# A change to a kernel

A Trainium2 kernel in Tile for eight cores. Each change is traced through the code before it is run; then its result is given, and at the end why.

## The inputs

From the reference program:

~~~python
kernel_name = 'mk_perceiver_d1_seqx_r2_7561ce'
~~~

The reference program's inputs, by name, type and shape, before any split over the cores:

~~~text
x: bfloat16 [2, 128, 512]
ctx_1024: bfloat16 [2, 2048, 512]
L0_xattn_Wq: bfloat16 [512, 512]
L0_xattn_bq: bfloat16 [512]
L0_xattn_Wk: bfloat16 [512, 512]
L0_xattn_bk: bfloat16 [512]
L0_xattn_Wv: bfloat16 [512, 512]
L0_xattn_bv: bfloat16 [512]
L0_xattn_Wo: bfloat16 [512, 512]
L0_xattn_bo: bfloat16 [512]
L0_attn_W_Q: bfloat16 [512, 512]
L0_attn_W_K: bfloat16 [512, 512]
L0_attn_W_V: bfloat16 [512, 512]
L0_ffn_W_r: bfloat16 [512, 512]
L0_ffn_W_k: bfloat16 [512, 512]
L0_ffn_W_v: bfloat16 [512, 512]
L0_ffn_mu_r: bfloat16 [512]
L0_ffn_mu_k: bfloat16 [512]
~~~

## The kernel

This version passes the check below.

~~~python
import numpy as np
import ml_dtypes
import concourse.bass as bass
import concourse.tile as tile
from concourse import mybir
ALU = mybir.AluOpType
ACT = mybir.ActivationFunctionType
AX = mybir.AxisListType
ET = mybir.EngineType
BF = mybir.dt.bfloat16
F32 = mybir.dt.float32
I32 = mybir.dt.int32
RG = [list(range(8))]
SCALE = float(1.0 / np.sqrt(32.0))
EPS = 1e-5
SAFE = 36.0
TW = ("L0_attn_W_Q", "L0_attn_W_K", "L0_attn_W_V", "L0_ffn_W_r", "L0_ffn_W_k", "L0_ffn_W_v")
VECS = ("L0_xattn_bq", "L0_xattn_bk", "L0_xattn_bv", "L0_xattn_bo", "L0_ffn_mu_r", "L0_ffn_mu_k")
def input_shard_spec():
    spec = {w: (("core_b", "hbm"), "core_a") for w in TW}
    spec["ctx_1024"] = ("core_a", ("core_b", "hbm"), None)
    return spec
def _const_tables():
    n = np.arange(128)
    ident = (n[:, None] == n[None, :]).astype(np.float32)
    b, j, p8 = n // 32, (n // 8) % 4, n % 8
    perm = (n[:, None] == (j * 32 + b * 8 + p8)[None, :]).astype(np.float32)
    negm = np.where(n[:, None] % 8 == n[None, :] % 8, 0.0, -30000.0).astype(np.float32)
    blk = (n[:, None] // 32 == np.arange(4)[None, :]).astype(np.float32)
    big = np.concatenate([ident, blk, perm, negm], axis=1).astype(ml_dtypes.bfloat16)
    hal = np.ones((8, 128, 1), np.float32)
    hal[0] = 0.0
    return big, hal
def kernel(tc, ins, outs):
    nc = tc.nc
    out = outs[0]
    big_np, hal_np = _const_tables()
    c_big = nc.inline_tensor(big_np, name="c_big")
    c_hal = nc.inline_tensor(hal_np, name="c_hal")
    with (
        tc.sbuf_pool(name="sb", bufs=1) as sb,
        tc.psum_pool(name="ps", bufs=1) as ps,
        tc.manual_schedule(),
    ):
        def one(tag, name, dt=F32):
            return ps.tile([128, 512] if dt == F32 else [128, 1024], dt, name=name, tag=tag)
        def tl(shape, name, dt=BF, **kw):
            return sb.tile(shape, dt, name=name, **kw)
        junk = tl([128, 512], "junk")
        nc.vector.memset(junk[:], 0.0)
        xb = tl([128, 512], "xb")
        ctxT = tl([128, 4, 512], "ctxT")
        wq = tl([128, 4, 512], "wq")
        wk = tl([128, 4, 512], "wk")
        wv = tl([128, 4, 512], "wv")
        wo = tl([128, 4, 512], "wo")
        w6 = tl([128, 3, 2, 128], "w6")
        wrk = tl([128, 2, 2, 128], "wrk")
        w5 = tl([128, 5, 2, 128], "w5")
        veca = tl([8, 128], "veca")
        vecb = tl([12, 128], "vecb")
        ib = tl([128, 132], "ib")
        pn = tl([128, 256], "pn")
        hal = tl([128, 1], "hal", F32)
        xo = tl([32, 512], "xo")
        def w4(name, lo, hi):
            return ins[name].rearrange("(k p) f -> p k f", p=128)[:, :, lo:hi]
        for h in range(2):
            nc.sync.dma_start_transpose(
                out=ctxT[:, 2 * h : 2 * h + 2, :], in_=ins["ctx_1024"][0][:, 256 * h : 256 * h + 256]
            )
        pid_a = nc.scalar.partition_id()
        nc.scalar.dma_start(
            out=xb[:], in_=ins["x"][bass.ds(pid_a // 4, 1), :, :].rearrange("a q f -> q (a f)")
        )
        def vec_load(i, eng):
            dst = veca[4 * i : 4 * i + 4, :] if i < 2 else vecb[4 * i - 8 : 4 * i - 4, :]
            eng.dma_start(out=dst, in_=ins[VECS[i]].rearrange("(a f) -> a f", a=4))
        vec_load(1, nc.scalar)
        vec_load(0, nc.scalar)
        nc.scalar.preload_act_table_set("natural_log_exp_and_others")
        nc.gpsimd.dma_start(out=ib[:], in_=c_big[:, 0:132])
        nc.gpsimd.dma_start(out=wk[:, :, 0:256], in_=w4("L0_xattn_Wk", 0, 256))
        nc.gpsimd.dma_start(out=wq[:, :, 0:256], in_=w4("L0_xattn_Wq", 0, 256))
        nc.gpsimd.dma_start(out=wk[:, :, 256:512], in_=w4("L0_xattn_Wk", 256, 512))
        nc.gpsimd.dma_start(out=wq[:, :, 256:512], in_=w4("L0_xattn_Wq", 256, 512))
        nc.gpsimd.dma_start(out=wv[:], in_=w4("L0_xattn_Wv", 0, 512))
        nc.gpsimd.dma_start(out=wo[:], in_=w4("L0_xattn_Wo", 0, 512))
        for i in (2, 3):
            vec_load(i, nc.gpsimd)
        for i, w in enumerate(TW):
            nc.sync.dma_start_transpose(
                out=w6[:, i] if i < 3 else wrk[:, i - 3] if i < 5 else w5[:, 4], in_=ins[w][:, :]
            )
        pid_sp = nc.sync.partition_id()
        for i in range(2):
            nc.sync.dma_start(
                out=vecb[8 + 2 * i : 10 + 2 * i, :],
                in_=ins[VECS[4 + i]][bass.ds((pid_sp // 4) * 256, 256)].rearrange("(a f) -> a f", a=2),
            )
        nc.sync.dma_start(out=pn[:], in_=c_big[:, 132:388])
        for a in range(2):
            nc.sync.dma_start(out=xo[16 * a : 16 * a + 16, :], in_=ins["x"][a, bass.ds(pid_sp * 16, 16), :])
        nc.sync.dma_start(out=hal[:], in_=c_hal[bass.ds(pid_sp, 1), :, :].rearrange("a p f -> p (a f)"))
        ident = ib[:, 0:128]
        blk = ib[:, 128:132]
        perm = pn[:, 0:128]
        negm = pn[:, 128:256]
        ones = tl([128, 128], "ones")
        onem = tl([128, 128], "onem")
        onec = tl([128, 1], "onec", F32)
        ism = tl([128, 32], "ism")
        nc.gpsimd.memset(ones[:], 1.0)
        nc.gpsimd.memset(onem[:], 1.0 / 512.0)
        nc.gpsimd.memset(onec[:], 1.0)
        mhalf = tl([128, 32], "mhalf", F32)
        nc.gpsimd.memset(mhalf[:], -0.5)
        epsc = tl([128, 1], "epsc", F32)
        nc.vector.memset(epsc[:], EPS)
        pid_v = nc.vector.partition_id()
        prev = (pid_v + 7) % 8
        wt = tl([128, 8, 16, 128], "wt")
        rcv = tl([128, 8, 128], "rcv")
        hrc = tl([128, 8, 10], "hrc")
        fin = [tl([16, 8, 4, 128], "fin%d" % a) for a in range(2)]
        t = one("B0", "warm")
        for i in range(8):
            nc.tensor.matmul(t[:], lhsT=junk[:, 0:128], rhs=junk[:], start=True, stop=True)
        st = tl([128, 6], "st", F32)
        mv = tl([128, 2], "mv", F32)
        lv = tl([128, 1], "lv", F32)
        rs = tl([128, 1], "rs", F32)
        xn = tl([128, 512], "xn")
        vcol = tl([128, 20], "vcol", F32)
        bqs = tl([128, 4], "bqs", F32)
        bq, bk, bo = vcol[:, 0:4], vcol[:, 4:8], vcol[:, 12:16]
        kT = tl([128, 4, 512], "kT")
        qT = tl([128, 4, 128], "qT")
        qr = tl([128, 4, 128], "qr")
        qa = tl([128, 4, 128], "qa")
        xnT = tl([128, 4, 128], "xnT")
        kmx = tl([128, 4], "kmx", F32)
        kbl = tl([128, 4, 4], "kbl")
        viob = tl([128, 4], "viob")
        vjk = tl([128, 4, 4], "vjk")
        cnt = tl([128, 4], "cnt", F32)
        safe = tl([128, 4], "safe", F32)
        pts = [tl([128, 4, 4, 128], "pt%d" % g) for g in range(4)]
        v = tl([128, 4, 4, 128], "v")
        snd = tl([128, 8, 2, 4, 16], "snd")
        hsnd = tl([128, 10], "hsnd")
        bvb = tl([128, 4], "bvb")
        mur, muk = vcol[:, 16:18], vcol[:, 18:20]
        kt_ = {}
        tbl = []
        qt_ = {}
        vt_ = {}
        sc = {}
        def kproj(m, lo=0, hi=4):
            if m not in kt_:
                kt_[m] = one(("S0", "S1", "S2", "B1")[m], "k%d" % m)
            for k in range(lo, hi):
                nc.tensor.matmul(
                    kt_[m][:],
                    lhsT=wk[:, k, m * 128 : (m + 1) * 128],
                    rhs=ctxT[:, k, :],
                    start=(k == 0),
                    stop=(k == 3),
                )
        def kevac(m, eng):
            if eng == "a":
                nc.scalar.activation(kT[:, m], kt_[m][:], ACT.Identity, bias=bk[:, m : m + 1])
            else:
                nc.vector.tensor_scalar(kT[:, m], kt_[m][:], bk[:, m : m + 1], None, ALU.add)
        def kmax(m):
            nc.vector.tensor_reduce(
                kmx[:, m : m + 1], kT[:, m], axis=AX.X, op=ALU.max, apply_absolute_value=True
            )
        def kblk(m):
            nc.vector.tensor_scalar(kbl[:, m], blk, kmx[:, m : m + 1], None, ALU.mult)
        def qproj(m):
            if m < 3:
                qt_[m] = one(("B2", "B1", "B2")[m], "q%d" % m)
            else:
                qt_[3] = qt_[2][:, 128:256]
            for k in range(4):
                nc.tensor.matmul(
                    qt_[m][:, 0:128],
                    lhsT=wq[:, k, m * 128 : (m + 1) * 128],
                    rhs=xnT[:, k, :],
                    start=(k == 0),
                    stop=(k == 3),
                )
        def qevac_a(m):
            nc.scalar.activation(qr[:, m], qt_[m][:, 0:128], ACT.Identity, bias=bqs[:, m : m + 1], scale=SCALE)
        def qevac2(m):
            nc.vector.scalar_tensor_tensor(
                qr[:, m : m + 2],
                qt_[m][:, 0:256].rearrange("p (m q) -> p m q", m=2),
                SCALE,
                bqs[:, m : m + 2].unsqueeze(2).to_broadcast([128, 2, 128]),
                ALU.mult,
                ALU.add,
            )
        def qabs_a(m):
            nc.scalar.activation(qa[:, m], qt_[m][:, 0:128], ACT.Abs, bias=bqs[:, m : m + 1], scale=SCALE)
        def qabs2(m, n=1):
            nc.vector.scalar_tensor_tensor(
                qa[:, m : m + n], qr[:, m : m + n], -1.0, qr[:, m : m + n], ALU.mult, ALU.max
            )
        def qgate(m, n=1):
            nc.vector.tensor_scalar(qT[:, m : m + n], qr[:, m : m + n], safe[:, m : m + 1], None, ALU.mult)
        def bound(g):
            nc.tensor.matmul(
                tb[:, 4 * g : 4 * g + 4], lhsT=qa[:, g, :], rhs=kbl[:, g, :], start=True, stop=True
            )
        def viol(g):
            nc.vector.tensor_scalar(
                vjk[:, g], tb[:, 4 * g : 4 * g + 4], SAFE, 0.0, ALU.is_gt, ALU.max, accum_out=viob[:, g : g + 1]
            )
        def gate(g):
            nc.tensor.matmul(tb[:, 16 + g : 17 + g], lhsT=ones[:], rhs=viob[:, g : g + 1], start=True, stop=True)
        def safeg(g):
            nc.vector.tensor_scalar(safe[:, g : g + 1], tb[:, 16 + g : 17 + g], 0.5, None, ALU.is_lt)
        def scores(g, lo=0, hi=4):
            if lo == 0:
                tags = (
                    ("S3", "S4", "S0", "S1"),
                    ("S2", "S3", "B2", "S4"),
                    ("S2", "S3", "B1", "B2"),
                    ("S2", "S3", "B1", "S1"),
                )[g]
                sc[g] = [one(tags[j], "s%d%d" % (g, j)) for j in range(4)]
            for kt in range(lo, hi):
                for j in range(4):
                    nc.tensor.matmul(
                        sc[g][j][:, kt * 128 : (kt + 1) * 128],
                        lhsT=kT[32 * j : 32 * j + 32, g, kt * 128 : (kt + 1) * 128],
                        rhs=(qT if g else qr)[32 * j : 32 * j + 32, g, :],
                        start=True,
                        stop=True,
                    )
        def expo(g):
            for j in range(4):
                nc.scalar.activation(
                    pts[g][:, j].rearrange("p k q -> p (k q)"),
                    sc[g][j][:],
                    ACT.Exp,
                    scale=1.0 if g else safe[:, 0:1],
                )
        def vproj(g, lo=0, hi=4):
            if lo == 0:
                vt_[g] = one(("S0", "S1", "S0", "B2")[g], "v%d" % g)
            for kt in range(lo, hi):
                for k in range(4):
                    nc.tensor.matmul(
                        vt_[g][:, kt * 128 : (kt + 1) * 128],
                        lhsT=ctxT[:, k, kt * 128 : (kt + 1) * 128],
                        rhs=wv[:, k, g * 128 : (g + 1) * 128],
                        start=(k == 0),
                        stop=(k == 3),
                    )
        def vevac(g, eng="v"):
            (nc.vector.tensor_copy if eng == "v" else nc.scalar.copy)(v[:, g].rearrange("p k d -> p (k d)"), vt_[g][:])
        def pv(g, z, dst):
            for kt in range(4):
                for j in range(4):
                    nc.tensor.matmul(
                        dst[32 * j : 32 * j + 32, :],
                        lhsT=ones[:, 0:32] if z else v[:, g, kt, 32 * j : 32 * j + 32],
                        rhs=pts[g][:, j, kt, :],
                        start=(kt == 0),
                        stop=(kt == 3),
                    )
        nc.vector.bn_stats(st[:], xb[:])
        nc.vector.bn_aggr(mv[:], st[:])
        nc.scalar.activation(lv[:], mv[:, 1:2], ACT.Ln, bias=epsc[:])
        nc.scalar.activation(rs[:], lv[:], ACT.Exp, scale=-0.5)
        kproj(0, 0, 2)
        kproj(1, 0, 1)
        kproj(0, 2, 4)
        nc.vector.tensor_scalar(xn[:], xb[:], mv[:, 0:1], rs[:], ALU.subtract, ALU.mult)
        t = one("B1", "pxt", BF)
        for k in range(4):
            nc.tensor.transpose(t[:, k * 128 : (k + 1) * 128], xn[:, k * 128 : (k + 1) * 128], ident)
        t_ = one("B0", "pveca", BF)
        nc.tensor.transpose(t_[:, 0:8], veca[:, :], ident[0:8, 0:8])
        nc.vector.tensor_copy(vcol[:, 0:8], t_[:, 0:8])
        kproj(1, 1, 4)
        nc.scalar.copy(xnT[:].rearrange("p a b -> p (a b)"), t[:, 0:512])
        kevac(0, "v")
        nc.vector.tensor_scalar(bqs[:], bq, SCALE, None, ALU.mult)
        kevac(1, "a")
        kmax(0)
        kblk(0)
        qproj(0)
        qproj(1)
        qevac_a(0)
        qabs_a(0)
        qevac_a(1)
        qabs_a(1)
        kmax(1)
        kproj(2)
        tb = one("B0", "tb")
        bound(0)
        viol(0)
        scores(0)
        kevac(2, "a")
        kblk(1)
        qproj(2)
        gate(0)
        safeg(0)
        expo(0)
        bound(1)
        viol(1)
        qproj(3)
        kproj(3, 0, 1)
        gate(1)
        safeg(1)
        qgate(1)
        kproj(3, 1, 4)
        qevac2(2)
        qabs2(2, 2)
        kmax(2)
        kblk(2)
        kevac(3, "v")
        scores(1)
        expo(1)
        vproj(0)
        bound(2)
        viol(2)
        vproj(1, 0, 2)
        gate(2)
        safeg(2)
        qgate(2)
        vproj(1, 2, 4)
        nc.tensor.matmul(tb[:, 32:44], lhsT=vecb[:], rhs=ident[0:12, 0:12], start=True, stop=True)
        vevac(0, "a")
        nc.vector.tensor_copy(vcol[:, 8:20], tb[:, 32:44])
        kmax(3)
        kblk(3)
        scores(2)
        expo(2)
        def pvevac(g):
            nc.vector.tensor_copy(
                snd[:, :, :, g, :], pvt[g][:, 0:256].rearrange("p (z s q) -> p s z q", z=2, s=8)
            )
        pvt = {}
        def pvg(g):
            pvt[g] = one(("S4", "S4", "S0")[g], "pv%d" % g)
            pv(g, 1, pvt[g][:, 128:256])
            pv(g, 0, pvt[g][:, 0:128])
        pvg(0)
        bound(3)
        viol(3)
        vevac(1)
        vproj(2, 0, 2)
        gate(3)
        safeg(3)
        qgate(3)
        pvevac(0)
        vproj(2, 2, 4)
        scores(3)
        expo(3)
        vevac(2)
        with tc.collective(
            replica_groups=RG, shared_outs=[wt[:], rcv[:], hrc[:], fin[0][:], fin[1][:]], sems=6
        ) as cc:
            s_w0, s_a, s_w1, s_h, s_f0, s_f1 = cc.sems
            def wbcast(h):
                dst = wt[:, :, 0:6, :] if h == 0 else wt[:, :, 6:16, :]
                src = w6 if h == 0 else w5
                inc = cc.remote_dma_broadcast_einops(
                    dst,
                    src[:].rearrange("p w k d -> p (w k) d"),
                    remote_sem=(s_w0, s_w1)[h],
                    repeat="R p w f -> S p R w f",
                )
                cc.wait_inc((s_w0, s_w1)[h], inc, acquire=[dst])
            wbcast(0)
            for i, mu in ((0, muk), (1, mur)):
                for kk in range(2):
                    nc.gpsimd.tensor_scalar(
                        w5[:, 2 * i, kk, :], wrk[:, 1 - i, kk, :], mu[:, kk : kk + 1], None, ALU.mult
                    )
                nc.gpsimd.tensor_tensor(w5[:, 2 * i + 1], wrk[:, 1 - i], w5[:, 2 * i], ALU.subtract)
            vproj(3)
            pvg(1)
            vevac(3)
            pvevac(1)
            nc.vector.tensor_copy(bvb[:], vcol[:, 8:12])
            pvg(2)
            pvevac(2)
            def woT(k, m):
                return wo[:, k, m * 128 : (m + 1) * 128]
            pz3 = one("S2", "pz3")
            pv(3, 1, pz3[:, 0:128])
            nc.scalar.copy(snd[:, :, 1, 3, :], pz3[:, 0:128].rearrange("p (s q) -> p s q", s=8))
            po3 = one("S3", "po3")
            pv(3, 0, po3[:, 0:128])
            nc.vector.tensor_copy(snd[:, :, 0, 3, :], po3[:, 0:128].rearrange("p (s q) -> p s q", s=8))
            def one(tag, name, dt=F32):
                tag = {"T": "S1", "P2": "S3", "P1": "S4", "B0": "B1", "B1": "B2", "X": "S2"}.get(tag, tag)
                return ps.tile([128, 512] if dt == F32 else [128, 1024], dt, name=name, tag=tag)
            inc_a = cc.remote_dma_broadcast_einops(
                rcv[:],
                snd[:].rearrange("p s z g q -> p s (z g q)"),
                remote_sem=s_a,
                rearrange="R p S f -> S p R f",
            )
            cc.wait_inc(s_a, inc_a, acquire=[rcv[:]])
            wbcast(1)
            def wtl(w):
                return lambda k, m: wt[:, 4 * (k // 2) + m, 2 * w + k % 2, :]
            def mm44(dst, lhs, rhs, start, stop=True):
                for m in range(4):
                    for k in range(4):
                        nc.tensor.matmul(
                            dst[:, m * 32 : (m + 1) * 32],
                            lhsT=lhs(k, m),
                            rhs=rhs[:, k],
                            start=start and k == 0,
                            stop=stop and k == 3 and (start or m == 3),
                        )
            def qkv(dst, lhs, cols, first=True, stop=True):
                lo, hi = cols
                for k in range(4):
                    for j in range(4):
                        nc.tensor.matmul(
                            dst[32 * j : 32 * j + 32, lo * 128 : hi * 128],
                            lhsT=lhs(k),
                            rhs=wt[:, 4 * (k // 2) : 4 * (k // 2) + 4, 0:6, 32 * j : 32 * j + 32].rearrange(
                                "p m (w kk) d -> p kk w m d", kk=2
                            )[:, k % 2, lo:hi],
                            start=(first and k == 0),
                            stop=(stop and k == 3),
                        )
            keep = one("S0", "keep")
            def spin(*cols):
                for n in cols:
                    nc.tensor.matmul(keep[:, 0:n], lhsT=junk[:, 0:128], rhs=junk[:, 0:n], start=True, stop=True)
            t = one("S1", "pbv")
            for m in range(4):
                for k in range(4):
                    nc.tensor.matmul(
                        t[:, m : m + 1], lhsT=woT(k, m), rhs=bvb[:, k : k + 1], start=(k == 0), stop=(k == 3)
                    )
            for k in range(4):
                nc.tensor.matmul(
                    t[:, 32 + k * 32 : 64 + k * 32],
                    lhsT=xo[:, k * 128 : (k + 1) * 128],
                    rhs=ident[0:32, 0:32],
                    start=True,
                    stop=True,
                )
            bsum = tl([128, 4], "bsum", F32)
            nc.vector.tensor_tensor(bsum[:], t[:, 0:4], bo, ALU.add)
            xpb = tl([128, 4, 32], "xpb", F32)
            nc.vector.tensor_tensor(
                xpb[:],
                t[:, 32:160].rearrange("p (a b) -> p a b", a=4),
                bsum[:].unsqueeze(2).to_broadcast([128, 4, 32]),
                ALU.add,
            )
            xhi = tl([128, 128], "xhi")
            xlo = tl([128, 128], "xlo")
            xpf = xpb[:].rearrange("p a b -> p (a b)")
            nc.vector.tensor_copy(xhi[:], xpf)
            nc.vector.tensor_tensor(xlo[:], xpf, xhi[:], ALU.subtract)
            wsn = tl([128, 384], "wsn")
            t = one("B0", "pws")
            qkv(t, lambda k: ones[:, 0:32], (0, 3))
            nc.scalar.activation(wsn[:], t[:, 0:384], ACT.Copy, scale=-1.0 / 32.0)
            nc.vector.memset(hsnd[:, 9:10], 0.0)
            nc.vector.tensor_reduce(cnt[:, 0:1], safe[:, 0:4], axis=AX.X, op=ALU.min)
            nc.vector.tensor_scalar(hsnd[:, 8:9], cnt[:, 0:1], 0.5, None, ALU.is_lt)
            for j in range(4):
                nc.gpsimd.tensor_scalar(ism[32 * j : 32 * j + 32, :], ident[32 * j : 32 * j + 32, 32 * j : 32 * j + 32], 1.0 / 512.0, None, ALU.mult)
            rv = rcv[:].rearrange("p (a i) f -> p a i f", a=2)
            zt = one("T", "mz")
            ot = one("X", "mo")
            for dst, lo in ((zt, 64), (ot, 0)):
                for i in range(4):
                    nc.tensor.matmul(
                        dst[:, 0:128], lhsT=ident, rhs=rv[:, :, i, lo : lo + 64], start=(i == 0), stop=(i == 3)
                    )
            res_t = ps.tile([128, 512], F32, name="res", tag="B0")
            res = res_t[:, 0:128]
            nc.tensor.matmul(res, lhsT=ident, rhs=xhi[:], start=True, stop=False)
            nc.tensor.matmul(res, lhsT=ident, rhs=xlo[:], start=False, stop=False)
            lz = tl([128, 128], "lz", F32)
            rz = tl([128, 128], "rz", F32)
            nc.scalar.activation(lz[:], zt[:, 0:128], ACT.Ln)
            nc.scalar.activation(rz[:], lz[:], ACT.Exp, scale=-1.0)
            atb = tl([128, 4, 32], "atb")
            nc.vector.tensor_tensor(
                atb[:].rearrange("p g (a q) -> p a g q", a=2),
                ot[:, 0:128].rearrange("p (a g q) -> p a g q", a=2, g=4),
                rz[:].rearrange("p (a g q) -> p a g q", a=2, g=4),
                ALU.mult,
            )
            spin(512, 512)
            mm44(res, woT, atb, False)
            spin(512, 256)
            x1b = tl([128, 4, 32], "x1b")
            nc.vector.tensor_copy(x1b[:].rearrange("p a b -> p (a b)"), res)
            res2_t = ps.tile([128, 512], F32, name="res2", tag="B0")
            res2 = res2_t[:, 0:128]
            tst = one("T", "pst")
            for k in range(4):
                for j in range(4):
                    nc.tensor.matmul(
                        tst[32 * j : 32 * j + 32, 0:32],
                        lhsT=x1b[:, k, :],
                        rhs=x1b[:, k, :],
                        start=(k == 0),
                        stop=(k == 3),
                    )
            tm = one("B1", "pmn")
            for k in range(4):
                for j in range(4):
                    nc.tensor.matmul(
                        tm[32 * j : 32 * j + 32, 32:33],
                        lhsT=x1b[:, k, :],
                        rhs=onem[:, 0:1],
                        start=(k == 0),
                        stop=(k == 3),
                    )
            for k in range(4):
                for j in range(4):
                    nc.tensor.matmul(
                        tm[32 * j : 32 * j + 32, 0:32],
                        lhsT=onem[:, 0:32],
                        rhs=x1b[:, k, :],
                        start=(k == 0),
                        stop=(k == 3),
                    )
            gj = tl([128, 32], "gj", F32)
            esq = tl([128, 1], "esq", F32)
            nc.vector.scalar_tensor_tensor(
                gj[:], tst[:, 0:32], 512.0 * EPS, ism[:], ALU.add, ALU.mult, accum_out=esq[:]
            )
            m2 = tl([128, 1], "m2", F32)
            lv1 = tl([128, 1], "lv1", F32)
            rs1 = tl([128, 1], "rs1", F32)
            mb = tl([128, 32], "mb")
            nc.scalar.activation(m2[:], tm[:, 32:33], ACT.Square)
            nc.scalar.copy(mb[:], tm[:, 0:32])
            nc.scalar.activation(lv1[:], m2[:], ACT.Ln, scale=-1.0, bias=esq[:])
            nc.scalar.activation(rs1[:], lv1[:], ACT.Exp, scale=-0.5)
            xl = lambda k: x1b[:, k, :]
            def qkv_mean(dst, cols, first):
                lo, hi = cols
                for j in range(4):
                    nc.tensor.matmul(
                        dst[32 * j : 32 * j + 32, lo * 128 : hi * 128],
                        lhsT=mb[32 * j : 32 * j + 32, :],
                        rhs=wsn[32 * j : 32 * j + 32, lo * 128 : hi * 128],
                        start=first,
                        stop=not first,
                    )
            tK = one("B0", "pK")
            tQ = one("P2", "pQ")
            tV = one("P1", "pV")
            qkv(tK, xl, (1, 2), True, False)
            qkv_mean(tK, (1, 2), False)
            qkv_mean(tQ, (0, 1), True)
            qkv_mean(tV, (2, 3), True)
            qkv(tQ, xl, (0, 1), False, True)
            krow = tl([128, 4, 32], "krow")
            nc.scalar.activation(krow[:].rearrange("p a b -> p (a b)"), tK[:, 128:256], ACT.Copy, scale=rs1[:])
            qcv = tQ[:, 0:128].rearrange("p (a b) -> p a b", a=4)
            qm = tl([128, 4], "qm", F32)
            nc.vector.tensor_reduce(qm[:], qcv, axis=AX.X, op=ALU.max)
            qs = tl([128, 4, 32], "qs", F32)
            nc.vector.tensor_tensor(qs[:], qcv, qm[:].unsqueeze(2).to_broadcast([128, 4, 32]), ALU.subtract)
            qe = tl([128, 4, 32], "qe", F32)
            nc.scalar.activation(qe[:], qs[:], ACT.Exp, scale=rs1[:])
            tk = one("B0", "ptk")
            tvp = one("T", "ptv")
            for hq in range(4):
                for b in range(4):
                    nc.tensor.matmul(
                        tk[32 * b : 32 * b + 32, 32 * hq : 32 * hq + 32],
                        lhsT=krow[:, hq, :],
                        rhs=perm[:, 32 * b : 32 * b + 32],
                        start=True,
                        stop=True,
                    )
            qkv(tV, xl, (2, 3), False, True)
            nc.tensor.matmul(res2, lhsT=ident, rhs=xhi[:], start=True, stop=False)
            nc.tensor.matmul(res2, lhsT=ident, rhs=xlo[:], start=False, stop=False)
            mm44(res2, woT, atb, False, False)
            vrow = tl([128, 4, 32], "vrow")
            nc.scalar.copy(vrow[:].rearrange("p a b -> p (a b)"), tV[:, 256:384])
            tkv = tk[:, 0:128].rearrange("p (h q) -> p h q", q=8)
            km = tl([128, 8], "km", F32)
            nc.vector.tensor_reduce(km[:], tkv.rearrange("p h q -> p q h"), axis=AX.X, op=ALU.max)
            ks = tl([128, 16, 8], "ks", F32)
            nc.vector.tensor_tensor(ks[:], tkv, km[:].unsqueeze(1).to_broadcast([128, 16, 8]), ALU.subtract)
            ke = tl([128, 16, 8], "ke")
            nc.scalar.activation(ke[:], ks[:], ACT.Exp)
            qsum = tl([128, 4], "qsum", F32)
            nc.vector.tensor_reduce(qsum[:], qe[:], axis=AX.X, op=ALU.add)
            qr_ = tl([128, 4], "qr_", F32)
            nc.vector.reciprocal(qr_[:], qsum[:])
            ksum = tl([128, 8], "ksum", F32)
            nc.vector.tensor_reduce(ksum[:], ke[:].rearrange("p h q -> p q h"), axis=AX.X, op=ALU.add)
            qn = tl([128, 4, 32], "qn")
            nc.vector.scalar_tensor_tensor(
                qn[:], qe[:], rs1[:], qr_[:].unsqueeze(2).to_broadcast([128, 4, 32]), ALU.mult, ALU.mult
            )
            kr = tl([128, 8], "kr", F32)
            nc.vector.reciprocal(kr[:], ksum[:])
            for b in range(4):
                for hq in range(4):
                    nc.tensor.matmul(
                        tvp[32 * hq : 32 * hq + 32, 32 * b : 32 * b + 32],
                        lhsT=perm[:, 32 * b : 32 * b + 32],
                        rhs=vrow[:, hq, :],
                        start=True,
                        stop=True,
                    )
            vb = tl([128, 4, 32], "vb")
            nc.scalar.copy(vb[:].rearrange("p a b -> p (a b)"), tvp[:, 0:128])
            ta = [one("S%d" % i, "pa%d" % i) for i in (2, 3, 4, 1)]
            for b in range(4):
                nc.tensor.matmul(ta[b][:, 0:128], lhsT=ident, rhs=negm, start=True, stop=False)
            tq = one("B1", "ptq")
            for hq in range(4):
                for b in range(4):
                    nc.tensor.matmul(
                        tq[32 * b : 32 * b + 32, 32 * hq : 32 * hq + 32],
                        lhsT=qn[:, hq, :],
                        rhs=perm[:, 32 * b : 32 * b + 32],
                        start=True,
                        stop=True,
                    )
            spin(512, 512)
            qb = tl([128, 16, 8], "qb")
            nc.vector.tensor_tensor(
                qb[:],
                tq[:, 0:128].rearrange("p (h q) -> p h q", q=8),
                kr[:].unsqueeze(1).to_broadcast([128, 16, 8]),
                ALU.mult,
            )
            kef = ke[:].rearrange("p h q -> p (h q)")
            qbf = qb[:].rearrange("p h q -> p (h q)")
            for b in range(4):
                nc.tensor.matmul(
                    ta[b][:, 0:128],
                    lhsT=kef[32 * b : 32 * b + 32, :],
                    rhs=qbf[32 * b : 32 * b + 32, :],
                    start=False,
                    stop=True,
                )
            spin(512, 256)
            am = tl([128, 4, 128], "am")
            for b in range(4):
                if b % 2 == 0:
                    nc.vector.tensor_scalar(am[:, b], ta[b][:, 0:128], 0.0, None, ALU.max)
                else:
                    nc.scalar.activation(am[:, b], ta[b][:, 0:128], ACT.Relu)
            for n, b in enumerate((1, 0, 3, 2)):
                for j in range(4):
                    nc.tensor.matmul(
                        res2[32 * j : 32 * j + 32, :].rearrange("p (h b q) -> p b h q", h=4, b=4)[:, b],
                        lhsT=vb[:, b, :],
                        rhs=am[:, b].rearrange("p (h j q) -> p j h q", h=4, j=4)[:, j],
                        start=False,
                        stop=(n == 3),
                    )
            spin(512, 256)
            x2b = tl([128, 4, 32], "x2b")
            sq2 = tl([128, 4, 32], "sq2")
            nc.scalar.copy(
                x2b[:].rearrange("p k (q a) -> p k a q", a=2), res2.rearrange("p (k a q) -> p k a q", k=4, a=2)
            )
            nc.vector.tensor_tensor(sq2[:], x2b[:], x2b[:], ALU.mult)
            tx = one("P2", "px2")
            for m in range(4):
                nc.tensor.matmul(
                    tx[32 * m : 32 * m + 32, 0:128], lhsT=x2b[:, m, :], rhs=ident, start=True, stop=True
                )
            tl2 = one("B0", "pl2")
            for o, src in ((0, x2b), (1, sq2)):
                for k in range(4):
                    nc.tensor.matmul(
                        tl2[:, 32 * o : 32 * o + 32],
                        lhsT=onem[:],
                        rhs=src[:, k, :],
                        start=(k == 0),
                        stop=(k == 3),
                    )
            x2r = tl([128, 128], "x2r")
            nc.vector.tensor_copy(x2r[:], tx[:, 0:128])
            tfk = [one("P1", "pfk0"), ps.tile([128, 512], F32, name="pfk1", tag="B0")]
            tfr = one("X", "pfr")
            for t in tfk:
                nc.tensor.matmul(t[:, 0:64], lhsT=ident, rhs=junk[:, 0:64], start=True, stop=False)
            spin(512, 512, 512, 512)
            msq = tl([128, 32], "msq", F32)
            nc.scalar.activation(msq[:], tl2[:, 0:32], ACT.Square)
            var2 = tl([128, 32], "var2", F32)
            nc.vector.tensor_tensor(var2[:], tl2[:, 32:64], msq[:], ALU.subtract)
            lv2 = tl([128, 32], "lv2", F32)
            rs2 = tl([128, 32], "rs2")
            nc.scalar.activation(lv2[:], var2[:], ACT.Ln, bias=epsc[:])
            nc.scalar.activation(rs2[:], lv2[:], ACT.Exp, scale=-0.5)
            nc.scalar.preload_act_table_set("sigmoid_and_others")
            xc = tl([128, 4, 32], "xc")
            nc.vector.tensor_tensor(
                xc[:], x2b[:], tl2[:, 0:32].unsqueeze(1).to_broadcast([128, 4, 32]), ALU.subtract
            )
            xs = tl([128, 4, 17, 2], "xs")
            xcv = xc[:].rearrange("p k (q a) -> p k q a", a=2)
            rsv = rs2[:].rearrange("p (q a) -> p q a", a=2)
            nc.vector.tensor_tensor(
                hsnd[:, 0:8].rearrange("p (k a) -> p k a", a=2),
                xcv[:, :, 15, :],
                rsv[:, 15, :].unsqueeze(1).to_broadcast([128, 4, 2]),
                ALU.mult,
            )
            inc_h = cc.remote_dma_broadcast_einops(hrc[:], hsnd[:], remote_sem=s_h, repeat="R p f -> S p R f")
            cc.wait_inc(s_h, inc_h, acquire=[hrc[:]])
            nc.vector.tensor_tensor(
                xs[:, :, 1:17, :], xcv, rsv.unsqueeze(1).to_broadcast([128, 4, 16, 2]), ALU.mult
            )
            def xsh(k, sh):
                return xs[:, k, sh : sh + 16, :].rearrange("p q a -> p (q a)")
            def kmix(h, w, sh):
                for n in range(2):
                    for k in range(4):
                        nc.tensor.matmul(
                            tfk[h][:, n * 32 : (n + 1) * 32],
                            lhsT=wtl(w)(k, 2 * h + n),
                            rhs=xsh(k, sh),
                            start=False,
                            stop=(sh == 0 and k == 3 and n == 1),
                        )
            def rmix(dst, w, lhs, first, last):
                for k in range(4):
                    for m in range(4):
                        nc.tensor.matmul(
                            dst[32 * m : 32 * m + 32, 0:128],
                            lhsT=lhs(k),
                            rhs=wtl(w)(k, m),
                            start=(first and k == 0),
                            stop=(last and k == 3),
                        )
            for h in range(2):
                kmix(h, 3, 1)
            rmix(tfr, 5, lambda k: xsh(k, 1), True, False)
            hv = hrc[:, bass.ds(prev, 1), 0:8].rearrange("p r (k a) -> p (r k) a", a=2)
            nc.vector.tensor_scalar(xs[:, :, 0, :], hv, hal[:], None, ALU.mult)
            for h in range(2):
                kmix(h, 4, 0)
            rmix(tfr, 6, lambda k: xsh(k, 0), False, True)
            ka = tl([128, 4, 32], "ka")
            krl = tl([128, 2, 64], "krl")
            for h in range(2):
                nc.scalar.activation(krl[:, h], tfk[h][:, 0:64], ACT.Relu)
                nc.vector.tensor_tensor(
                    ka[:, 2 * h : 2 * h + 2].rearrange("p a b -> p (a b)"), krl[:, h], krl[:, h], ALU.mult
                )
            rg = tl([128, 128], "rg", F32)
            nc.scalar.activation(rg[:], tfr[:, 0:128], ACT.Sigmoid)
            tv = one("T", "pfv")
            rmix(tv, 7, lambda k: ka[:, k, :], True, True)
            yt = tl([128, 128], "yt", F32)
            yo = tl([128, 128], "yo")
            nc.vector.tensor_tensor(yt[:], tv[:, 0:128], rg[:], ALU.mult)
            nc.vector.tensor_tensor(yo[:], yt[:], x2r[:], ALU.add)
            for a, s_f in enumerate((s_f0, s_f1)):
                inc_f = cc.remote_dma_broadcast_einops(
                    fin[a][:], yo[a:128:2, :], remote_sem=s_f, repeat="R (m q) f -> S q R m f", sizes={"m": 4}
                )
                cc.wait_inc(s_f, inc_f, acquire=[fin[a][:]])
        for a in range(2):
            nc.sync.dma_start(
                out=out[a].rearrange("(r q) f -> q r f", q=16), in_=fin[a][:].rearrange("q r m f -> q r (m f)")
            )
~~~

## The check

Each version is built for the chip and then run in the instruction-level simulator with its race detector on. The run must end, and the outputs must be finite and agree with the reference within bounds. A version can fail by a data race, a semaphore race, a deadlock, NaN or inf, wrong values, a read of memory that it has not written, or a refusal by the build. The simulator fills memory that was never written with NaN and refuses most reads of bytes that still belong to an earlier tile. Tile gives a tile its slot at its first write; tiles of one tag take their slots in the order in which the code first writes them, while other ready work may be reordered; a deadlock over slots is found when the kernel is built.

## Change 1, to the kernel above

~~~diff
--- before.py
+++ after.py
@@ -120,7 +120,8 @@
         pid_v = nc.vector.partition_id()
         prev = (pid_v + 7) % 8
         wt = tl([128, 8, 16, 128], "wt")
-        rcv = tl([128, 8, 128], "rcv")
+        rcv = tl([128, 8, 64], "rcv")
+        rcz = tl([128, 8, 64], "rcz")
         hrc = tl([128, 8, 10], "hrc")
         fin = [tl([16, 8, 4, 128], "fin%d" % a) for a in range(2)]
         t = one("B0", "warm")
@@ -147,7 +148,7 @@
         safe = tl([128, 4], "safe", F32)
         pts = [tl([128, 4, 4, 128], "pt%d" % g) for g in range(4)]
         v = tl([128, 4, 4, 128], "v")
-        snd = tl([128, 8, 2, 4, 16], "snd")
+        snd = tl([128, 2, 8, 4, 16], "snd")
         hsnd = tl([128, 10], "hsnd")
         bvb = tl([128, 4], "bvb")
         mur, muk = vcol[:, 16:18], vcol[:, 18:20]
@@ -343,7 +344,7 @@
         expo(2)
         def pvevac(g):
             nc.vector.tensor_copy(
-                snd[:, :, :, g, :], pvt[g][:, 0:256].rearrange("p (z s q) -> p s z q", z=2, s=8)
+                snd[:, :, :, g, :], pvt[g][:, 0:256].rearrange("p (z s q) -> p z s q", z=2, s=8)
             )
         pvt = {}
         def pvg(g):
@@ -364,9 +365,9 @@
         expo(3)
         vevac(2)
         with tc.collective(
-            replica_groups=RG, shared_outs=[wt[:], rcv[:], hrc[:], fin[0][:], fin[1][:]], sems=6
+            replica_groups=RG, shared_outs=[wt[:], rcv[:], rcz[:], hrc[:], fin[0][:], fin[1][:]], sems=7
         ) as cc:
-            s_w0, s_a, s_w1, s_h, s_f0, s_f1 = cc.sems
+            s_w0, s_z, s_a, s_w1, s_h, s_f0, s_f1 = cc.sems
             def wbcast(h):
                 dst = wt[:, :, 0:6, :] if h == 0 else wt[:, :, 6:16, :]
                 src = w6 if h == 0 else w5
@@ -395,16 +396,23 @@
                 return wo[:, k, m * 128 : (m + 1) * 128]
             pz3 = one("S2", "pz3")
             pv(3, 1, pz3[:, 0:128])
-            nc.scalar.copy(snd[:, :, 1, 3, :], pz3[:, 0:128].rearrange("p (s q) -> p s q", s=8))
+            nc.scalar.copy(snd[:, 1, :, 3, :], pz3[:, 0:128].rearrange("p (s q) -> p s q", s=8))
+            inc_z = cc.remote_dma_broadcast_einops(
+                rcz[0:128:32],
+                snd[0:128:32, 1].rearrange("p s g q -> p s (g q)"),
+                remote_sem=s_z,
+                rearrange="R p S f -> S p R f",
+            )
+            cc.wait_inc(s_z, inc_z, acquire=[rcz[0:128:32]])
             po3 = one("S3", "po3")
             pv(3, 0, po3[:, 0:128])
-            nc.vector.tensor_copy(snd[:, :, 0, 3, :], po3[:, 0:128].rearrange("p (s q) -> p s q", s=8))
+            nc.vector.tensor_copy(snd[:, 0, :, 3, :], po3[:, 0:128].rearrange("p (s q) -> p s q", s=8))
             def one(tag, name, dt=F32):
                 tag = {"T": "S1", "P2": "S3", "P1": "S4", "B0": "B1", "B1": "B2", "X": "S2"}.get(tag, tag)
                 return ps.tile([128, 512] if dt == F32 else [128, 1024], dt, name=name, tag=tag)
             inc_a = cc.remote_dma_broadcast_einops(
                 rcv[:],
-                snd[:].rearrange("p s z g q -> p s (z g q)"),
+                snd[:, 0].rearrange("p s g q -> p s (g q)"),
                 remote_sem=s_a,
                 rearrange="R p S f -> S p R f",
             )
@@ -468,22 +476,38 @@
             nc.vector.tensor_copy(xhi[:], xpf)
             nc.vector.tensor_tensor(xlo[:], xpf, xhi[:], ALU.subtract)
             wsn = tl([128, 384], "wsn")
-            t = one("B0", "pws")
-            qkv(t, lambda k: ones[:, 0:32], (0, 3))
-            nc.scalar.activation(wsn[:], t[:, 0:384], ACT.Copy, scale=-1.0 / 32.0)
+            def wsum(w):
+                t = one(("P2", "B0", "P1")[w], "pws%d" % w)
+                qkv(t, lambda k: ones[:, 0:32], (w, w + 1))
+                nc.scalar.activation(
+                    wsn[:, w * 128 : (w + 1) * 128], t[:, w * 128 : (w + 1) * 128], ACT.Copy, scale=-1.0 / 32.0
+                )
+            wsum(1)
             nc.vector.memset(hsnd[:, 9:10], 0.0)
             nc.vector.tensor_reduce(cnt[:, 0:1], safe[:, 0:4], axis=AX.X, op=ALU.min)
             nc.vector.tensor_scalar(hsnd[:, 8:9], cnt[:, 0:1], 0.5, None, ALU.is_lt)
             for j in range(4):
                 nc.gpsimd.tensor_scalar(ism[32 * j : 32 * j + 32, :], ident[32 * j : 32 * j + 32, 32 * j : 32 * j + 32], 1.0 / 512.0, None, ALU.mult)
-            rv = rcv[:].rearrange("p (a i) f -> p a i f", a=2)
             zt = one("T", "mz")
+            for i in range(4):
+                for j in range(4):
+                    nc.tensor.matmul(
+                        zt[32 * j : 32 * j + 32, 0:128],
+                        lhsT=ones[32 * j : 32 * j + 1, 0:32],
+                        rhs=rcz[32 * j : 32 * j + 1].rearrange("p (a i) f -> p a i f", a=2)[:, :, i],
+                        start=(i == 0),
+                        stop=(i == 3),
+                    )
+            wsum(0)
             ot = one("X", "mo")
-            for dst, lo in ((zt, 64), (ot, 0)):
-                for i in range(4):
-                    nc.tensor.matmul(
-                        dst[:, 0:128], lhsT=ident, rhs=rv[:, :, i, lo : lo + 64], start=(i == 0), stop=(i == 3)
-                    )
+            for i in range(4):
+                nc.tensor.matmul(
+                    ot[:, 0:128],
+                    lhsT=ident,
+                    rhs=rcv[:].rearrange("p (a i) f -> p a i f", a=2)[:, :, i],
+                    start=(i == 0),
+                    stop=(i == 3),
+                )
             res_t = ps.tile([128, 512], F32, name="res", tag="B0")
             res = res_t[:, 0:128]
             nc.tensor.matmul(res, lhsT=ident, rhs=xhi[:], start=True, stop=False)
@@ -492,6 +516,7 @@
             rz = tl([128, 128], "rz", F32)
             nc.scalar.activation(lz[:], zt[:, 0:128], ACT.Ln)
             nc.scalar.activation(rz[:], lz[:], ACT.Exp, scale=-1.0)
+            wsum(2)
             atb = tl([128, 4, 32], "atb")
             nc.vector.tensor_tensor(
                 atb[:].rearrange("p g (a q) -> p a g q", a=2),
@@ -499,7 +524,6 @@
                 rz[:].rearrange("p (a g q) -> p a g q", a=2, g=4),
                 ALU.mult,
             )
-            spin(512, 512)
             mm44(res, woT, atb, False)
             spin(512, 256)
             x1b = tl([128, 4, 32], "x1b")
@@ -574,7 +598,7 @@
             nc.vector.tensor_reduce(qm[:], qcv, axis=AX.X, op=ALU.max)
             qs = tl([128, 4, 32], "qs", F32)
             nc.vector.tensor_tensor(qs[:], qcv, qm[:].unsqueeze(2).to_broadcast([128, 4, 32]), ALU.subtract)
-            qe = tl([128, 4, 32], "qe", F32)
+            qe = tl([128, 4, 32], "qe")
             nc.scalar.activation(qe[:], qs[:], ACT.Exp, scale=rs1[:])
             tk = one("B0", "ptk")
             tvp = one("T", "ptv")
@@ -592,7 +616,7 @@
             nc.tensor.matmul(res2, lhsT=ident, rhs=xlo[:], start=False, stop=False)
             mm44(res2, woT, atb, False, False)
             vrow = tl([128, 4, 32], "vrow")
-            nc.scalar.copy(vrow[:].rearrange("p a b -> p (a b)"), tV[:, 256:384])
+            nc.scalar.activation(vrow[:].rearrange("p a b -> p (a b)"), tV[:, 256:384], ACT.Copy, scale=rs1[:])
             tkv = tk[:, 0:128].rearrange("p (h q) -> p h q", q=8)
             km = tl([128, 8], "km", F32)
             nc.vector.tensor_reduce(km[:], tkv.rearrange("p h q -> p q h"), axis=AX.X, op=ALU.max)
@@ -602,14 +626,12 @@
             nc.scalar.activation(ke[:], ks[:], ACT.Exp)
             qsum = tl([128, 4], "qsum", F32)
             nc.vector.tensor_reduce(qsum[:], qe[:], axis=AX.X, op=ALU.add)
-            qr_ = tl([128, 4], "qr_", F32)
+            qr_ = tl([128, 4], "qr_")
             nc.vector.reciprocal(qr_[:], qsum[:])
             ksum = tl([128, 8], "ksum", F32)
             nc.vector.tensor_reduce(ksum[:], ke[:].rearrange("p h q -> p q h"), axis=AX.X, op=ALU.add)
             qn = tl([128, 4, 32], "qn")
-            nc.vector.scalar_tensor_tensor(
-                qn[:], qe[:], rs1[:], qr_[:].unsqueeze(2).to_broadcast([128, 4, 32]), ALU.mult, ALU.mult
-            )
+            nc.vector.tensor_tensor(qn[:], qe[:], qr_[:].unsqueeze(2).to_broadcast([128, 4, 32]), ALU.mult)
             kr = tl([128, 8], "kr", F32)
             nc.vector.reciprocal(kr[:], ksum[:])
             for b in range(4):
@@ -636,7 +658,7 @@
                         start=True,
                         stop=True,
                     )
-            spin(512, 512)
+            spin(512, 256)
             qb = tl([128, 16, 8], "qb")
             nc.vector.tensor_tensor(
                 qb[:],
@@ -676,7 +698,9 @@
             nc.scalar.copy(
                 x2b[:].rearrange("p k (q a) -> p k a q", a=2), res2.rearrange("p (k a q) -> p k a q", k=4, a=2)
             )
-            nc.vector.tensor_tensor(sq2[:], x2b[:], x2b[:], ALU.mult)
+            nc.scalar.activation(
+                sq2[:].rearrange("p k (q a) -> p k a q", a=2), res2.rearrange("p (k a q) -> p k a q", k=4, a=2), ACT.Square
+            )
             tx = one("P2", "px2")
             for m in range(4):
                 nc.tensor.matmul(
@@ -767,7 +791,7 @@
             nc.scalar.activation(rg[:], tfr[:, 0:128], ACT.Sigmoid)
             tv = one("T", "pfv")
             rmix(tv, 7, lambda k: ka[:, k, :], True, True)
-            yt = tl([128, 128], "yt", F32)
+            yt = tl([128, 128], "yt")
             yo = tl([128, 128], "yo")
             nc.vector.tensor_tensor(yt[:], tv[:, 0:128], rg[:], ALU.mult)
             nc.vector.tensor_tensor(yo[:], yt[:], x2r[:], ALU.add)
~~~

### Trace

1. The hunks, in order.
 - `rcv` shrinks to [128, 8, 64], and a new `rcz` has the same shape.
 - `snd` becomes [128, 2, 8, 4, 16], with z outermost.
 - `pvevac` uses `p z s q`.
 - The collective lists `rcz[:]` and has `sems=7`, with `s_z` unpacked second.
 - The pz3 copy goes to `snd[:, 1, :, 3, :]`. A new broadcast of partitions 0, 32, 64, 96 goes to `rcz` on `s_z`. The po3 copy goes to `snd[:, 0, :, 3, :]`, and the `s_a` broadcast sends `snd[:, 0]`.
 - One `pws` becomes `wsum(1)`, `wsum(0)` and `wsum(2)`, on tags B0, P2 and P1.
 - `zt` is formed by K=1 matmuls, and `ot` alone uses `rcv`.
 - `spin(512, 512)` before `mm44(res, ...)` goes; a later spin shrinks to (512, 256).
 - `qe`, `qr_` and `yt` become bf16. `rs1` moves from `qn` to `vrow`. `sq2` is made by ScalarE from `res2`.

2. Does the `snd` layout stay consistent? In `pvt[g]`, columns 0:128 hold the numerator and 128:256 the denominator. Splitting `(z s q)` with z=2, s=8 gives q=16, so z=0 is the numerator. The target `snd[:, :, :, g, :]` is [128, 2, 8, 16], the same order as the source. For g=3 the pz3 copy fills z=1 with [128, 8, 16] and the po3 copy fills z=0. Slots g=0..2 come from the three `pvevac` calls, all written before the pz3 copy. All bytes of `snd[:, 1]` have a writer before the first send, and all of `snd[:, 0]` before the second.

3. Is the new send sound? Its source `snd[0:128:32, 1]` becomes [4, 8, 64], and its destination `rcz[0:128:32]` is [4, 8, 64], so `"R p S f -> S p R f"` has p=4, S=8, R=8, f=64. Each peer receives its s slice in slot R. Partition steps occur only in dim 0 of the DMA, where the Trainium skill's DMA page takes partitions from. A strided partition source already appears as `yo[a:128:2, :]`; a strided destination names each element once. The increment returned as `inc_z` is what `wait_inc` waits for, on its own semaphore.

4. Could `s_z` and `s_a` be mixed, or a wait form a cycle across cores? `s_z` is incremented by one broadcast and waited on by one `wait_inc`; likewise `s_a`. Every core's z send needs its own pz3 copy and earlier evacuations, none of which needs a peer's z or `rcv`. If the z wait blocked a queue before the `s_a` send, every peer's z send would still already precede that peer's wait. The later write to `snd[:, 0, :, 3, :]` is disjoint from the z half being read. No cycle, and no shared count.

5. Does the `zt` matmul read unwritten `rcz`? Only partitions 0, 32, 64 and 96 are ever delivered. For j=0 the operand is `rcz[0:1]`, for j=1 `rcz[32:33]`, for j=3 `rcz[96:97]`. The rearrangement gives [1, 2, 64] per i, 128 columns, matching `zt[32 * j : 32 * j + 32, 0:128]`. The stationary is `ones[32 * j : 32 * j + 1, 0:32]`, memset early. Every byte read is delivered and acquired.

6. Is one partition enough for the value? `pv(g, 1, ...)` uses `ones[:, 0:32]` as stationary, so rows 32j to 32j+31 of the denominator are equal. A product of a one-row ones vector with row 32j reproduces that value on 32 rows. The sum over i=0..3 accumulates the four context shards for each a, as the old identity product did. The column order (a, g, q) is what `rz` is rearranged from.

7. Do the four row tiles disturb each other in bank S1? For a given j all four i use row tile j and quadrant j; each quadrant's i=0 has `start=True`, which clears only that quadrant's bits. The Trainium skill's PSUM page quotes AWS that different row tiles may not access one bank at once, but the collision it measured is for two row tiles in one bank × quadrant, and its bank rule is per quadrant. Here the quadrants differ: (0,0), (32,32), (64,64), (96,96). `qkv_mean` in the same kernel has this geometry with K=32. No collision follows.

8. The new PSUM tags. After the remap B0→B1, P2→S3, P1→S4, X→S2, T→S1. `wsum(1)` is in B1, where `pws` stood; `pK` follows in B1. `wsum(0)` is in S3, after `po3`, which VectorE reads into `snd`; `pQ` follows. `wsum(2)` is in S4, after `pv1`, read by `pvevac(1)`; `pV` follows. Could the order deadlock? PE runs wsum(1), zt, wsum(0), ot, res start, wsum(2), mm44. ScalarE runs wsn 1, wsn 0, lz, rz, wsn 2. Each ScalarE item needs only PE work ahead of it, and `mm44` needs `atb`, which needs rz and ot, both earlier. `pQ` needs wsn 0, done before lz. The order is consistent.

9. Is `wsn` complete? `wsum(w)` writes psum columns w*128 to (w+1)*128, through `qkv(..., (w, w + 1))`, and copies the same columns. `qkv_mean` reads 128:256, 0:128 and 256:384, written by w=1, 0 and 2. Complete.

10. Does removing `spin(512, 512)` lose a wait? It wrote only `keep` in S0, which nothing reads. `keep` is now first written by the spin after `mm44`, with `pv2` long evacuated. The open `res` group in B0 is not touched by `wsum(2)` in S4, a different bank, so its bits stay set for `mm44`.

11. Is the `rs1` move algebraically right? The old `qn` was qe·rs1/qsum, with unscaled `vrow`. `perm` maps partition j*32+b*8+p8 to the same token b*8+p8 for q, k and v. `negm` leaves only pairs with equal p8 inside block b, so query and value belong to one token. The score passes through a max with 0, which commutes with positive rs1; off-token entries stay far below zero under -30000. Scaling v by that token's rs1 gives the same product. `krow` already uses `ACT.Copy, scale=rs1[:]` in this form.

12. Low precision. `qsum` stays F32, so no reduction accumulates into bf16. `qr_` is a bf16 reciprocal output, elementwise. `qn` was bf16 before, so extra rounding is a few parts per thousand in one branch. `yt` is rounded once before `yo`, itself bf16. Both are small.

13. `sq2` from `res2`: the same rearrangement on both sides as the `x2b` copy, so columns agree. Could `pfk1` overwrite `res2` in B0 too soon? The slot is released after its last reader, now the ScalarE square, and `tl2` needs `sq2` anyway. The squares are taken unrounded while the mean uses rounded `x2b`; the variance shifts little. Square is already used for `m2`, so its table set is served.

14. Weighing: no fault was found. The riskiest new access is the PE read of sparsely written `rcz`, closed by `rcz[32 * j : 32 * j + 1]` naming exactly the partitions in `rcz[0:128:32]`. What is left is how the collective builder treats a 4-partition strided destination, which the printed lines do not show. The forecast is a pass.

Verdict before the run: it passes the check (chance of passing: 79 in 100).

### Result

The version was refused by the build.

~~~text
ValueError: Not accumulating in float32! This might be a precision bug. Fix or silence `with nc.allow_low_precision(reason=...):`
~~~

## Trying a fix

The message refuses an instruction whose result is not float32; it names no line, so the culprit is found by comparison. The reductions `qsum` and `ksum` still write F32, and `ksum` already read the bf16 `ke`. The bf16 results of `tensor_tensor` (`qn`, `yt`) and of `activation` (`qe`, `vrow`, `sq2`) have accepted precedents in `atb`, `x1b` and `mb`. What remains is `nc.vector.reciprocal(qr_[:], qsum[:])`: `qr_` went from F32 to the default bf16 of `tl`, while the other reciprocal, `kr`, stays F32. The builder likely applies its accumulation test to the output of `reciprocal`. Step 12 listed that output and judged only its rounding. The repair gives `reciprocal` a float32 tile; the declaration of `qr_` is the one place, and `qn` may stay a bf16 product.

~~~diff
--- before.py
+++ after.py
@@ -627,5 +627,5 @@
             qsum = tl([128, 4], "qsum", F32)
             nc.vector.tensor_reduce(qsum[:], qe[:], axis=AX.X, op=ALU.add)
-            qr_ = tl([128, 4], "qr_")
+            qr_ = tl([128, 4], "qr_", F32)
             nc.vector.reciprocal(qr_[:], qsum[:])
             ksum = tl([128, 8], "ksum", F32)
~~~

With `qr_` in F32 both reciprocals again have float32 outputs. `qn` then multiplies a bf16 tile by an F32 one, as `xlo` already subtracts mixed types. The tile grows by 8 bytes per partition, its former size. What the refusal may have hidden is the send into `rcz[0:128:32]` with its four partitions, and the K=1 matmuls into `zt`; the trace found both sound, so a pass is likely. Chance of passing: 85 in 100.

The patched version passed the check.

The pass confirms that the bfloat16 output of `reciprocal` was what the build refused, and shows no second fault; the patched version was not run on a chip. The patch cures the fault for the check and gives up only the narrowing of `qr_`. Where in the builder the test sits is not printed; that it applies to `reciprocal` rests on the message and on this one-line patch. Two precedents were misnamed: `x1b` is written by `tensor_copy` and `mb` by `nc.scalar.copy`; for an `activation` with bfloat16 output, `krow` serves.

## Why change 1 failed

The deciding rule is a test of output dtype in the builder: a `reciprocal` that writes bfloat16 is refused unless `allow_low_precision` encloses it, although it is elementwise and sums nothing. The rule comes from the message together with the run in which one restored dtype was enough. Before the change `qr_` met it through its explicit F32, since `tl` otherwise takes `dt=BF`. The numerical gain is small, because `qn` is bfloat16 in any case.

On a chip. The build refuses this version, so no program exists and nothing reaches a chip.

The trace in hindsight. Step 12 failed. It wrote "`qsum` stays F32, so no reduction accumulates into bf16. `qr_` is a bf16 reciprocal output, elementwise", and closed on the size of the rounding. It took only reductions to be at issue. The exact rule is not in the printed code, but a clue is: every `reciprocal` output in the passing kernel, `qr_` and `kr`, is F32, and the check's list names a refusal by the build as a way to fail. The step had the one changed output dtype of a `reciprocal` in hand and did not ask whether the builder accepts it.

Step 14's "no fault was found" and its forecast of a pass inherit that error. It put the remaining risk on the strided `rcz[0:128:32]` destination. The patched version keeps that broadcast and passes, so that doubt was misplaced. Step 4's supposition of a wait blocking a queue also does not apply by default: `cc.wait_inc` executes nothing and holds this core's later accesses to the acquired buffer. Its conclusion of no cycle stands.

To carry over. When a change narrows the output tile of a `reciprocal` from float32 to bfloat16, expect the builder's "Not accumulating in float32!" check to refuse it unless `allow_low_precision` encloses it, even though nothing is summed.
